# A change to a kernel

A Trainium2 kernel in raw Bass. Each change is traced through the code before it is run; then its result is given, and at the end why.

## The inputs

From the reference program:

~~~python
kernel_name = 'mk_flamingo_gated_d1_seqx_r4_378b94'
~~~

The reference program's inputs, by name, type and shape:

~~~text
x: float32 [16, 256, 256]
ctx_1024: float32 [16, 256, 256]
g_xattn: float32 [1]
g_ffn: float32 [1]
L0_xattn_gamma_media: float32 [256]
L0_xattn_beta_media: float32 [256]
L0_xattn_gamma_lat: float32 [256]
L0_xattn_beta_lat: float32 [256]
L0_xattn_Wq: float32 [256, 1024]
L0_xattn_bq: float32 [1024]
L0_xattn_Wkv: float32 [256, 2048]
L0_xattn_bkv: float32 [2048]
L0_xattn_Wo: float32 [1024, 256]
L0_xattn_bo: float32 [256]
L0_ffn_Wg: float32 [256, 8]
L0_ffn_bg: float32 [8]
L0_ffn_W1: float32 [8, 256, 1024]
L0_ffn_b1: float32 [8, 1024]
L0_ffn_W2: float32 [8, 1024, 256]
L0_ffn_b2: float32 [8, 256]
~~~

## The kernel

This version passes the check below. Parts that the changes do not touch are left out, as marked.

~~~python
from contextlib import ExitStack
import concourse.bass as bass
from concourse import mybir
F32 = mybir.dt.float32
F32R = mybir.dt.float32r
I32 = mybir.dt.int32
U32 = mybir.dt.uint32
ALU = mybir.AluOpType
ACT = mybir.ActivationFunctionType
AX_X = mybir.AxisListType.X
P = 128
B, T, D = 16, 256, 256
H, DH = 8, 128
INNER = H * DH
KEYS = 2 * T
E, F, TOP = 8, 1024, 2
# ... lines 17 to 19 left out
KD = D // P
TT = T // P
JT = KEYS // P
STEPS = B * H
TOKENS = B * T
TOK_TILES = TOKENS // P
PAIRS = TOKENS * TOP
SUB = 2
TILE = SUB * P
# ... lines 29 to 38 stand in the diff
LISTS = E * LIST_TILES + LATE_SUB
HALF = INNER // 2
FT = F // P
PB = 2
PAIR_N = FT // PB
PAIR_W = PB * P
N_PAIRS = N_TILES * PAIR_N
N_RAW, N_PH, N_HS, N_HT, N_XT, N_XG, N_YO = 2, 3, 2, 3, 2, 2, 2
N_W1S = PAIR_N
LAG = 2
LEAD = 2
# ... lines 50 to 56 left out
E_STEP = 5
W_STEP = 6
# ... lines 59 to 66 stand in the diff
    for i in range(STEPS + 2):
        units = []
# ... lines 69 to 85 left out
    after = [(kind, B - 1) for kind in "tgr"]
# ... lines 87 to 89 left out
        self.eng, self.sem, self.n = eng, sem, 0
    def mark(self, instruction):
        self.n += 1
        instruction.then_inc(self.sem, 1)
    def wait(self):
        self.eng.wait_ge(self.sem, self.n)
# ... lines 96 to 100 left out
def build(nc, A):
    before, steps, after = plan_units()
    order = before + [u for s in steps for u in s] + after
    number = {u: n for n, u in enumerate(order)}
# ... lines 105 to 108 left out
    with ExitStack() as top:
        def sem(name):
            return top.enter_context(nc.semaphore(name))
        def alloc(stack, name, shape, dt=F32):
            return stack.enter_context(nc.sbuf_tensor(name, shape, dt))
# ... lines 114 to 116 left out
        ident = alloc(top, "ident", [P, P])
        iota8 = alloc(top, "iota8", [P, E])
        lane = alloc(top, "lane", [P, 1])
        lists = dict(
            ids=alloc(top, "ids", [P, TOK_TILES]),
# ... lines 122 to 127 stand in the diff
            slot=alloc(top, "slot", [P, N_SUB], I32),
            wcol=alloc(top, "wcol", [P, N_SUB]),
            wjunk=alloc(top, "wjunk", [P, E]),
            warm=alloc(top, "warm", [P, E]),
# ... lines 132 to 138 stand in the diff
            begin=alloc(top, "begin", [P, E + 1]),
        )
# ... lines 141 to 143 left out
        with ExitStack() as second:
            w2_raw = alloc(second, "w2_raw", [P, E, FT, D])
        with ExitStack() as third:
            work = dict(
# ... lines 148 to 160 stand in the diff
            work.update(
                yo=[alloc(third, f"yo{i}", [P, SUB, D]) for i in range(N_YO)],
                b2=alloc(third, "b2", [P, E * D]),
            )
            w1_raw = {1: alloc(third, "w1_raw1", [P, KD, F])}
# ... lines 166 to 168 left out
            work.update(
                xg=[[alloc(third, f"xg{i}_{s}", [P, ROW]) for s in range(SUB)] for i in range(N_XG)],
# ... lines 171 to 174 left out
        dram = dict(
            xhat=nc.dram_tensor("xhat_rows", (TOKENS + P, ROW), F32, kind="Internal").ap(),
            lists=nc.dram_tensor("expert_lists", (LISTS, P), F32, kind="Internal").ap(),
        )
# ... lines 179 to 220 left out
def layer(nc, programs, A, sem, alloc, space, early, step, work, lists, ident, iota8, lane, dram,
# ... lines 222 to 226 left out
    with ExitStack() as ctx:
# ... lines 228 to 276 left out
        ones = late("ones", [P, P])
        start = late("start", [P, E])
        counts = late("counts", [P, 2, E, TT])
        total = late("total", [P, E])
# ... lines 281 to 283 left out
        by_place = late("by_place", [P, E, E])
        tiles_i = late("tiles_i", [P, E], I32)
        tiles = late("tiles", [P, E])
        length = late("length", [P, E + 1])
        end = late("end", [P, E + 1])
        zero = late("zero", [P, E + 1])
        offset = late("offset", [P, E + 1])
# ... lines 291 to 303 left out
        rs_a = sb("rs_a", [P, 4])
# ... lines 305 to 316 stand in the diff
                return banks.enter_context(nc.psum_tensor(name, [P, 512], F32))
# ... lines 318 to 329 left out
        order = before + [u for s in steps for u in s] + after
# ... lines 331 to 354 left out
        s_pthi, s_ptlo = sem("pt_hi"), sem("pt_lo")
# ... lines 356 to 361 left out
        s_x2st = [sem(f"x2_stored{i}") for i in range(2)]
        s_rowst = [sem(f"rows_stored{i}") for i in range(2)]
        s_pad, s_listed, s_row = sem("padding_rows"), sem("listed"), sem("row_ready")
        s_padz, s_chosen, s_place, s_routing = sem("padding_zero"), sem("chosen"), sem("places"), sem("routing_consts")
        s_dve, s_pool = sem("dve_self"), sem("pool_self")
        s_early, s_early_names, s_early_token = sem("home_known"), sem("early_names_in"), sem("early_tokens")
        s_w1 = [sem(f"w1_in{i}") for i in range(N_RAW)]
        s_w2 = [sem(f"w2_in{i}") for i in range(E)]
        s_b1, s_b2, s_home_b2 = sem("b1_in"), sem("b2_in"), sem("home_b2_in")
        s_g = [sem(f"gathered{i}") for i in range(N_XG)]
# ... lines 372 to 406 stand in the diff
        def wait_read(eng, unit):
            eng.wait_ge(s_aread if unit[0] in "zt" else s_read, read_number[unit] + 1)
# ... lines 409 to 438 left out
        def _(sp):
# ... lines 440 to 484 left out
            def load_w2(at):
                e = read_int(sp, order_i, at, E - 1)
                sp.dma_start(w2_raw[:, at, :, :],
                             A["L0_ffn_W2"][bass.ds(e, 1), :, :].rearrange("o (g p) d -> p (o g) d", p=P))\
                    .then_inc(s_w2[at], 16)
            def load_w1(t):
                e = expert_of(sp, t)
                sp.dma_start(w1_raw[w1_at(t)[0]][:, :, :],
                             A["L0_ffn_W1"][bass.ds(e, 1), :, :].rearrange("o (k p) f -> p (o k) f", p=P))\
                    .then_inc(s_w1[w1_at(t)[0]], 16)
# ... lines 495 to 505 stand in the diff
                load_w2(1)
            for b in range(B):
# ... lines 508 to 521 stand in the diff
                    load(b + 3)
# ... lines 523 to 536 stand in the diff
        def _(pool):
            own = Later(pool, s_pool)
            pool.memset(ident[:, :], 0.0).then_inc(s_ident0, 1)
# ... lines 540 to 590 left out
            def routing_constants():
# ... lines 592 to 595 left out
                pool.memset(ones[:, :], 1.0).then_inc(s_routing, 1)
# ... lines 597 to 599 left out
                own.wait()
                pool.affine_select(out=below[:, :], in_=below[:, :], compare_op=ALU.is_gt, fill=0.0,
                                   base=0, pattern=[[1, P]], channel_multiplier=-1).then_inc(s_routing, 1)
            def list_tokens(b):
# ... lines 604 to 610 stand in the diff
                        pool.indirect_dma_start(
                            out=dram["lists"].rearrange("l (p o) -> (l p) o", o=1),
                            out_offset=bass.IndirectOffsetOnAxis(ap=place[:, q:q + 1].bitcast(U32), axis=0),
                            in_=ids[:, TT * b + t:TT * b + t + 1], in_offset=None,
                        ).then_inc(s_listed, 16)
            def split_kv(c):
                wait_read(pool, ("z", (c, KD - 1)))
                if c >= 2:
                    pool.wait_ge(s_full, number["q", H * (c - 1) - 1] + 1)
# ... lines 620 to 631 left out
            def gather(t, s):
                if t >= N_XG:
                    pool.wait_ge(s_px, t - N_XG + 1)
                    pool.wait_ge(s_w, SUB * (t - N_XG + 1))
                u = SUB * t + s
                source = dram["xhat"][0:EARLY_B * T, :] if t < EARLY else dram["xhat"]
                pool.indirect_dma_start(
                    out=xg[t % N_XG][s][:, :], out_offset=None, in_=source,
                    in_offset=bass.IndirectOffsetOnAxis(ap=token[:, u:u + 1].bitcast(U32), axis=0),
                ).then_inc(s_g[t % N_XG], 16)
            def scatter(t, s):
                u = SUB * t + s
                pool.wait_ge(s_yo, u + 1)
                if u:
                    pool.wait_ge(s_add, 16 * u)
                else:
                    for i in range(2):
                        pool.wait_ge(s_x2st[i], 16 * (B // 2))
                pool.indirect_dma_start(
# ... lines 651 to 664 stand in the diff
            routing_constants()
            prepare_a(1)
            for i in range(STEPS + 2):
# ... lines 668 to 680 left out
                if i == GATHER_STEP:
                    pool.wait_ge(s_early_token, 1)
                    for k in range(2):
                        pool.wait_ge(s_rowst[k], 16 * (EARLY_B // 2))
                if GATHER_STEP <= i < GATHER_STEP + N_XG:
                    for s in range(SUB):
                        gather(i - GATHER_STEP, s)
# ... lines 688 to 716 stand in the diff
        def _(act):
# ... lines 718 to 752 left out
            def hi_x(t):
                act.wait_ge(s_px, t + 1)
                if t >= N_XT:
                    act.wait_ge(s_ph, PAIR_N * (t - N_XT + 1))
# ... lines 757 to 763 stand in the diff
            def w1_hi(n):
                t, j = divmod(n, PAIR_N)
                buffer, filled = w1_at(t)
                act.wait_ge(s_w1[buffer], 16 * filled)
                if n >= N_W1S:
                    act.wait_ge(s_ph, n - N_W1S + 1)
                act.activation(w1s[n % N_W1S][0][:, :, :], w1_raw[buffer][:, :, j * PAIR_W:(j + 1) * PAIR_W],
                               ACT.Copy).then_inc(s_w1hi, 1)
            def silu(n, e):
                j = n % PAIR_N
                act.wait_ge(s_ph, n + 1)
                if n >= N_HS:
                    act.wait_ge(s_hlo, n - N_HS + 1)
                for g in range(PB):
                    last = act.activation(hs[n % N_HS][:, g, :], ph[n % N_PH][:, g * TILE:(g + 1) * TILE], ACT.Silu,
                                          bias=b1t[:, bass.ds(e * FT + (PB * j + g), 1)])
                last.then_inc(s_silu, 1)
            def hi_h(n):
                act.wait_ge(s_silu, n + 1)
                if n >= N_HT:
                    act.wait_ge(s_l2, n - N_HT + 1)
                act.activation(ht[n % N_HT][0][:, :, :], hs[n % N_HS][:, :, :], ACT.Copy).then_inc(s_hhi, 1)
# ... lines 786 to 797 left out
            for i in range(STEPS + 2):
                units = [u for u in steps[i] if u in hi_number]
                if 1 <= i <= STEPS:
                    for t in range(2):
                        act.wait_ge(s_turn, 2 * (i - 1) + t + 1)
# ... lines 803 to 809 stand in the diff
                if i < STEPS:
                    exp(i, 0)
                    exp(i, 1)
# ... lines 813 to 851 stand in the diff
                while piece < w2_by(n):
                    w2_hi(piece)
                    piece += 1
        @program("tensor")
        def _(pe):
            def unit(kind, at):
# ... lines 858 to 928 left out
            def out_proj(n):
                b, h = n // H, n % H
                wait_read(pe, ("o", n))
                if h == 0 and b:
                    pe.wait_ge(s_projr, b)
                for t in range(TT):
                    last = product(pe, proj[:, t * D:(t + 1) * D], [s[:, t * P:(t + 1) * P] for s in ot[n % 2]],
                                   [s[:, h, :] for s in wo], h == 0 and t == 0, h == H - 1,
                                   skip_group_check=True)
                if h == H - 1:
                    last.then_inc(s_proj, 1)
            def turn_x(t):
                pe.wait_ge(s_g[t % N_XG], 16 * SUB * (t // N_XG + 1))
                if t >= 3:
                    pe.wait_ge(s_xlo, t - 1)
                for k in range(KD):
                    for s in range(SUB):
                        last = pe.transpose(turned_bank(t)[:, (k * SUB + s) * P:(k * SUB + s + 1) * P],
                                            xg[t % N_XG][s][:, k * P:(k + 1) * P], ident[:, :])
                last.then_inc(s_px, 1)
            def hidden(n):
# ... lines 950 to 955 left out
                for g in range(PB):
                    for k in range(KD):
                        last = product(pe, ph[n % N_PH][:, g * TILE:(g + 1) * TILE],
                                       [s[:, k, g * P:(g + 1) * P] for s in w1s[n % N_W1S]],
                                       [s[:, k, :] for s in xt[t % N_XT]], k == 0, k == KD - 1)
                last.then_inc(s_ph, 1)
# ... lines 962 to 979 stand in the diff
                        last = product(pe, py[t % 2][:, s * D:(s + 1) * D],
                                       [h[:, g, s * P:(s + 1) * P] for h in ht[n % N_HT]], right,
                                       j == 0 and g == 0 and s == 0, j == PAIR_N - 1 and g == PB - 1,
                                       skip_group_check=True)
# ... lines 984 to 994 stand in the diff
                    weights_split(pe, u[0])
                unit(*u)
            for i in range(STEPS + 2):
                if i == 1:
# ... lines 999 to 1041 stand in the diff
            def moments(name, tiles, mv, done, used, turn, at=0):
                dve.wait_ge(used, turn)
                for n, t in enumerate(tiles, at):
                    own.mark(dve.bn_stats(stats[name][:, n, :], t))
                own.wait()
# ... lines 1047 to 1160 left out
            def maximum(n):
# ... lines 1162 to 1164 left out
                own.wait()
                dve.tensor_scalar(nbias[:, n % 2, :], smax[:, n % 2, :], -SCALE, None, ALU.mult).then_inc(s_max, 1)
            def reciprocal_sum(n):
                dve.wait_ge(s_exp, TT * (n + 1))
                dve.reciprocal(rsum[:, n % 2, :], ssum[:, n % 2, :]).then_inc(s_rsum, 1)
            def find_home():
# ... lines 1171 to 1193 stand in the diff
                    own.wait()
                own.wait()
# ... lines 1196 to 1200 left out
                                     ALU.logical_shift_right))
                do(dve.tensor_copy(tiles[:, :], tiles_i[:, :]))
# ... lines 1203 to 1209 stand in the diff
                own.mark(dve.tensor_tensor(jump[:, :], offset[:, 1:E + 1], offset[:, 0:E], ALU.subtract))
                do(dve.tensor_scalar(gone[:, :], end[:, 0:E], lane[:, 0:1], None, ALU.is_le))
                own.mark(dve.scalar_tensor_tensor(out=by_place[:, 0, 0:E], in0=gone[:, :], scalar=1.0, in1=jump[:, :],
                                                  op0=ALU.mult, op1=ALU.mult, accum_out=skipped[:, :]))
                do(dve.scalar_tensor_tensor(out=by_place[:, 1, 0:E - 1], in0=gone[:, 0:E - 1], scalar=1.0,
                                            in1=gone[:, 0:E - 1], op0=ALU.mult, op1=ALU.mult,
# ... lines 1216 to 1241 stand in the diff
                dve.tensor_tensor(lo[:, :, :], turned_bank(t)[:, :].rearrange("p (k t) -> p k t", k=KD),
                                  hi[:, :, :].bitcast(F32), ALU.subtract).then_inc(s_xlo, 1)
            def w1_lo(n):
                t, j = divmod(n, PAIR_N)
                dve.wait_ge(s_w1hi, w1_number(n) + 1)
                hi, lo = w1s[n % N_W1S]
# ... lines 1248 to 1254 stand in the diff
                dve.wait_ge(s_hhi, n + 1)
                hi, lo = ht[n % N_HT]
                dve.tensor_tensor(lo[:, :, :], hs[n % N_HS][:, :, :], hi[:, :, :].bitcast(F32), ALU.subtract)\
                    .then_inc(s_hlo, 1)
            def take_weights(t):
                dve.wait_ge(s_g[t % N_XG], 16 * SUB * (t // N_XG + 1))
                for s in range(SUB):
# ... lines 1262 to 1280 stand in the diff
                    dve.wait_ge(s_add, 16 * SUB * (t - N_YO + 1))
                dve.tensor_tensor(yo[t % N_YO][:, :, :], py[t % 2][:, :].rearrange("p (s d) -> p s d", s=SUB),
                                  bias.unsqueeze(1).to_broadcast([P, SUB, D]), ALU.add).then_inc(s_pyr, 1)
# ... lines 1284 to 1310 left out
            for i in range(STEPS + 2):
# ... lines 1312 to 1314 left out
                if 1 <= i <= STEPS:
                    for t in range(2):
                        dve.wait_ge(s_pthi, 2 * (i - 1) + t + 1)
                        dve.tensor_tensor(pt[1][:, 2 * t:2 * t + 2, :],
# ... lines 1319 to 1324 stand in the diff
                if i < STEPS:
# ... lines 1326 to 1337 left out
                            part(b - 1)
# ... lines 1339 to 1388 stand in the diff
_INS = ['x', 'ctx_1024', 'g_xattn', 'g_ffn', 'L0_xattn_gamma_media', 'L0_xattn_beta_media', 'L0_xattn_gamma_lat',
# ... lines 1390 to 1405 left out
~~~

## The check

Each version is built for the chip and then run in the instruction-level simulator with its race detector on. The run must end, and the outputs must be finite and agree with the reference within bounds. A version can fail by a data race, a semaphore race, a deadlock, NaN or inf, wrong values, a read of memory that it has not written, or a refusal by the build. The simulator fills memory that was never written with NaN and refuses most reads of bytes that still belong to an earlier tile.

## Change 1, to the kernel above

~~~diff
--- before.py
+++ after.py
@@ -29,10 +29,12 @@
 N_TILES = (PAIRS + E * (TILE - 1)) // TILE
 N_SUB = N_TILES * SUB
 ROW = D + E
-EARLY = 3
+HOME_TILES = (3, 2)
+EARLY = sum(HOME_TILES)
 EARLY_B = 14
-HOME_TILES = EARLY + 1
-assert EARLY_B * T * TOP // E > EARLY * TILE
+assert EARLY_B * T * TOP // E > HOME_TILES[0] * TILE
+assert -(-EARLY_B * T * (TOP - 1) // (E - 1)) >= HOME_TILES[1] * TILE
+HOME_SUB = [n * SUB for n in HOME_TILES]
 EARLY_SUB = EARLY * SUB
 LATE_SUB = N_SUB - EARLY_SUB
 LIST_TILES = TOKENS // P
@@ -59,8 +61,9 @@
 L_STEP = 7
 HOME_STEP = EARLY_B * H + H
 GATHER_STEP = HOME_STEP + 2
-W1_STEP = HOME_STEP + 3
-W2_STEPS = {STEPS - 3: (0, 1), STEPS - 2: (2, 3), STEPS - 1: (4, 5), STEPS: (6, 7)}
+W1_STEP = HOME_STEP + 2
+W2_STEPS = {STEPS - 1: (0, 1), STEPS: (2, 3)}
+NAMES_PAIR = 14
 def plan_units():
     before = [("z", (0, k)) for k in range(KD)] + [("k", 0), ("q", 0)] + [("v", (0, w)) for w in range(JT)]
     steps = []
@@ -122,6 +125,7 @@
             place=alloc(top, "place", [P, TOP * TT], I32),
             row=alloc(top, "row", [P, 1], I32),
             rowslot=alloc(top, "rowslot", [P, 1]),
+            rowexp=alloc(top, "rowexp", [P, 1]),
             token=alloc(top, "token", [P, N_SUB], I32),
             early_names=alloc(top, "early_names", [P, EARLY_SUB]),
             expert=alloc(top, "expert", [P, N_SUB], I32),
@@ -132,7 +136,7 @@
             b1t=alloc(top, "b1t", [P, E * FT]),
             most=alloc(top, "most", [P, 8]),
             most_at=alloc(top, "most_at", [P, 8], U32),
-            home=alloc(top, "home", [P, 1]),
+            home=alloc(top, "home", [P, 2]),
             order_f=alloc(top, "order_f", [P, E]),
             order_i=alloc(top, "order_i", [P, E], I32),
             is_place=alloc(top, "is_place", [P, E, E]),
@@ -148,13 +152,11 @@
                 w2=[alloc(third, f"w2_{s}", [P, E, FT, D], F32R) for s in ("lo", "hi")][::-1],
                 hs=[alloc(third, f"hs{i}", [P, PB, TILE]) for i in range(N_HS)],
                 names=alloc(third, "names", [P, P]),
-                home_b2=alloc(third, "home_b2", [P, D]),
-                slotf=alloc(third, "slotf", [P, LATE_SUB]),
-                slotm=alloc(third, "slotm", [P, LATE_SUB]),
+                home_b2=alloc(third, "home_b2", [P, 2, D]),
                 expf=alloc(third, "expf", [P, LATE_SUB]),
-                diag=alloc(third, "diag", [P, LATE_SUB]),
+                diag=alloc(third, "diag", [P, 2, LATE_SUB]),
             )
-            used = 4 * (P + D + 4 * LATE_SUB)
+            used = 4 * P + 8 * D + -(-4 * LATE_SUB // 32) * 32 + -(-8 * LATE_SUB // 32) * 32
             space(third, "unused_ot", 4 * NARROW - used)
             ht = {i: [alloc(third, f"ht{i}_{s}", [P, PB, TILE], F32R) for s in pair] for i in range(1, N_HT)}
             xt = {1: [alloc(third, f"xt1_{s}", [P, KD, TILE], F32R) for s in pair]}
@@ -305,12 +307,12 @@
         rs_b = sb("rs_b", [P, TT])
         pad_ids = sb("pad_ids", [P, P])
         x2, rows = [x2_0, x2_1], [rows0, rows1]
-        (ids, place, row, rowslot, token, early_names, expert, slot, wcol, wjunk, warm, b1t, most, most_at, home, order_f,
+        (ids, place, row, rowslot, rowexp, token, early_names, expert, slot, wcol, wjunk, warm, b1t, most, most_at, home, order_f,
          order_i, is_place, begin) = (lists[n] for n in (
-             "ids", "place", "row", "rowslot", "token", "early_names", "expert", "slot", "wcol", "wjunk", "warm", "b1t",
+             "ids", "place", "row", "rowslot", "rowexp", "token", "early_names", "expert", "slot", "wcol", "wjunk", "warm", "b1t",
              "most", "most_at", "home", "order_f", "order_i", "is_place", "begin"))
-        (w2, hs, names, home_b2, slotf, slotm, expf, diag, ht, xt, yo, b2, w1_raw, xg, w1s, w2_raw) = (
-            work[n] for n in ("w2", "hs", "names", "home_b2", "slotf", "slotm", "expf", "diag", "ht", "xt", "yo", "b2",
+        (w2, hs, names, home_b2, expf, diag, ht, xt, yo, b2, w1_raw, xg, w1s, w2_raw) = (
+            work[n] for n in ("w2", "hs", "names", "home_b2", "expf", "diag", "ht", "xt", "yo", "b2",
                               "w1_raw", "xg", "w1s", "w2_raw"))
         with ExitStack() as banks:
             def bank(name):
@@ -372,35 +374,40 @@
         s_diag, s_names, s_turned, s_token, s_tables = (
             sem("row_slots"), sem("names_in"), sem("names_turned"), sem("token_ready"), sem("tables"))
         s_w1hi, s_w1lo = sem("w1_hi"), sem("w1_lo")
-        s_w2hi, s_w2lo, s_w2hi_pool, s_w2lo_pool = sem("w2_hi"), sem("w2_lo"), sem("w2_hi_pool"), sem("w2_lo_pool")
+        s_w2hi, s_w2lo = sem("w2_hi"), sem("w2_lo")
         s_px, s_xhi, s_xlo = sem("x_turned"), sem("xt_hi"), sem("xt_lo")
         s_ph, s_silu, s_hhi, s_hlo = sem("hidden"), sem("hidden_act"), sem("ht_hi"), sem("ht_lo")
         s_l2, s_pyr, s_w, s_yo, s_add = sem("y_pair"), sem("y_read"), sem("w_ready"), sem("y_out"), sem("added")
         s_warm = sem("table_warm")
-        N_HOME_READY = 3
-        N_BEGIN = 5
+        N_HOME_READY = 4
         N_TABLES = 3
-        POOL_PLACE = 2
-        W2_ORDER = [1, 0] + [s for s in range(2, E) if s != POOL_PLACE]
-        HOME_W2 = W2_ORDER.index(0) * PAIR_N
-        W2_PIECES = len(W2_ORDER) * PAIR_N
-        W2_BEFORE = 2 * PAIR_N
+        W2_PIECES = E * PAIR_N
+        W2_BEFORE = PAIR_N
         def w2_by(n):
-            return W2_BEFORE + min(W2_PIECES - W2_BEFORE, n + max(0, n - 6))
+            return W2_BEFORE + min(W2_PIECES - W2_BEFORE, n + max(0, n - 12))
         def w2_piece(at, j):
             blocks = slice(PB * j, PB * (j + 1))
             return w2_raw[:, at, blocks, :], w2[0][:, at, blocks, :], w2[1][:, at, blocks, :]
         def w1_at(t):
-            if t < HOME_TILES:
+            if t < HOME_TILES[0]:
                 return 0, 1
-            i, k = (t - HOME_TILES) % N_RAW, (t - HOME_TILES) // N_RAW
-            return i, k + 1 + (i == 0)
+            if t < EARLY:
+                return 0, 2
+            i, k = (t - EARLY) % N_RAW, (t - EARLY) // N_RAW
+            return i, k + 1 + (2 if i == 0 else 0)
         def w1_number(n):
-            return n % PAIR_N if n < HOME_TILES * PAIR_N else n - (HOME_TILES - 1) * PAIR_N
+            t, j = divmod(n, PAIR_N)
+            if t < EARLY:
+                return j + (PAIR_N if t >= HOME_TILES[0] else 0)
+            return n - (EARLY - 2) * PAIR_N
+        def splits_w1(n):
+            return n < N_PAIRS and n // PAIR_N in [0, HOME_TILES[0]] + list(range(EARLY, N_TILES))
+        def home_of(t):
+            return int(t >= HOME_TILES[0])
         def read_int(eng, tensor, column, top):
             return eng.value_load(tensor[0:1, column:column + 1], min_val=0, max_val=top)
         def expert_of(eng, t):
-            return read_int(eng, order_i, 0, E - 1) if t < HOME_TILES else read_int(eng, expert, SUB * t, E - 1)
+            return read_int(eng, order_i, home_of(t), E - 1) if t < EARLY else read_int(eng, expert, SUB * t, E - 1)
         N_ROUTING = 5
         N_PAD = 2 + -(-LISTS // P)
         N_AFFINE, N_BIAS, N_SMALL = 4, 3, 4
@@ -495,11 +502,12 @@
             def load_home():
                 sp.wait_ge(s_early, N_HOME_READY)
                 sp.wait_ge(s_listed, 16 * TOP * TT * EARLY_B)
-                e = read_int(sp, order_i, 0, E - 1)
+                by_expert = dram["lists"][0:E * LIST_TILES, :].rearrange("(e l) p -> e l p", e=E)
                 with nc.allow_non_contiguous_dma(reason="tokens on the partitions"):
-                    sp.dma_start(early_names[:, :], dram["lists"][0:E * LIST_TILES, :]
-                                 .rearrange("(e l) p -> e l p", e=E)[bass.ds(e, 1), 0:EARLY_SUB, :]
-                                 .rearrange("o l p -> p (o l)")).then_inc(s_early_names, 16)
+                    for i, n in enumerate(HOME_SUB):
+                        e = read_int(sp, order_i, i, E - 1)
+                        sp.dma_start(early_names[:, i * HOME_SUB[0]:i * HOME_SUB[0] + n],
+                                     by_expert[bass.ds(e, 1), 0:n, :].rearrange("o l p -> p (o l)"))                            .then_inc(s_early_names, 16)
                 load_w1(0)
                 sp.wait_ge(s_kvt, B)
                 load_w2(0)
@@ -508,14 +516,17 @@
                 if b == EARLY_B:
                     load_home()
                 if b == B - 1:
+                    sp.wait_ge(s_w1lo, PAIR_N)
+                    load_w1(HOME_TILES[0])
                     for kind in "kqv":
                         sp.wait_ge(s_full, max(number[u] for u in number if u[0] == kind) + 1)
                     for at in range(2, E):
                         load_w2(at)
                     sp.wait_ge(s_proj, B)
-                    e = read_int(sp, order_i, 0, E - 1)
-                    sp.dma_start(home_b2[:, :], A["L0_ffn_b2"][bass.ds(e, 1), :].rearrange("o d -> (o d)")
-                                 .partition_broadcast(P)).then_inc(s_home_b2, 16)
+                    for i in range(2):
+                        e = read_int(sp, order_i, i, E - 1)
+                        sp.dma_start(home_b2[:, i, :], A["L0_ffn_b2"][bass.ds(e, 1), :].rearrange("o d -> (o d)")
+                                     .partition_broadcast(P)).then_inc(s_home_b2, 16)
                 sp.wait_ge(s_x2, b + 1)
                 sp.dma_start(ov[b], x2[b % 2][:, :, :]).then_inc(s_x2st[b % 2], 16)
                 if b + 3 < B:
@@ -523,14 +534,14 @@
                 sp.wait_ge(s_rows, b + 1)
                 sp.dma_start(rv[b], rows[b % 2][:, :, :]).then_inc(s_rowst[b % 2], 16)
             sp.wait_ge(s_tables, N_TABLES)
-            sp.wait_ge(s_w1lo, PAIR_N)
-            load_w1(HOME_TILES)
+            sp.wait_ge(s_w1lo, 2 * PAIR_N)
+            load_w1(EARLY)
             for i in range(2):
                 sp.wait_ge(s_x2st[i], 16 * (B // 2))
                 sp.wait_ge(s_rowst[i], 16 * (B // 2))
-            load_w1(HOME_TILES + 1)
+            load_w1(EARLY + 1)
             sp.dma_start(b2[:, :], A["L0_ffn_b2"].rearrange("e d -> (e d)").partition_broadcast(P)).then_inc(s_b2, 16)
-            for t in range(HOME_TILES + N_RAW, N_TILES):
+            for t in range(EARLY + N_RAW, N_TILES):
                 sp.wait_ge(s_w1lo, w1_number(PAIR_N * (t - N_RAW)) + PAIR_N)
                 load_w1(t)
         @program("gpsimd")
@@ -604,7 +615,7 @@
                 pool.wait_ge(s_place, b + 1)
                 pool.wait_ge(s_pad, 16 * N_PAD)
                 if b >= EARLY_B:
-                    pool.wait_ge(s_early_names, 16)
+                    pool.wait_ge(s_early_names, 32)
                 for k in range(TOP):
                     for t in range(TT):
                         q = k * TT + t
@@ -651,14 +662,6 @@
                     out=A["out"], out_offset=bass.IndirectOffsetOnAxis(ap=token[:, u:u + 1].bitcast(U32), axis=0),
                     in_=yo[t % N_YO][:, s, :], in_offset=None, compute_op=ALU.add,
                 ).then_inc(s_add, 16)
-            def split_w2():
-                pool.wait_ge(s_w2[POOL_PLACE], 16)
-                pool.wait_ge(s_ptlo, 2 * STEPS)
-                for j in range(PAIR_N):
-                    raw, hi, lo = w2_piece(POOL_PLACE, j)
-                    pool.tensor_copy(hi, raw).then_inc(s_w2hi_pool, 1)
-                    pool.wait_ge(s_w2hi_pool, j + 1)
-                    pool.tensor_tensor(lo, raw, hi.bitcast(F32), ALU.subtract).then_inc(s_w2lo_pool, 1)
             prepare_a(0)
             prepare_b(0)
             lo_weights(pool, "pool", "v")
@@ -688,29 +691,25 @@
             for s in range(SUB):
                 gather(2, s)
             norm_rows(B - 1)
-            split_w2()
-            list_tokens(B - 1)
-            scatter(0, 0)
-            pool.wait_ge(s_row, 1)
-            pool.wait_ge(s_listed, 16 * TOP * TT * B)
-            pool.indirect_dma_start(
-                out=names[0:LATE_SUB, 0:P], out_offset=None, in_=dram["lists"],
-                in_offset=bass.IndirectOffsetOnAxis(ap=row[0:LATE_SUB, :].bitcast(U32), axis=0),
-            ).then_inc(s_names, 16)
-            scatter(0, 1)
-            pool.wait_ge(s_rowst[1], 16 * (B // 2))
-            pool.wait_ge(s_token, 1)
-            for s in range(SUB):
-                gather(EARLY, s)
-            scatter(1, 0)
-            for s in range(SUB):
-                gather(EARLY + 1, s)
-            for t in range(EARLY, N_TILES + 1):
-                scatter(t - 2, 1)
+            for t in range(1, N_TILES + 1):
+                if t >= 2:
+                    scatter(t - 2, 1)
+                if t + N_XG == EARLY:
+                    pool.wait_ge(s_rowst[1], 16 * (B // 2))
+                    pool.wait_ge(s_token, 1)
                 if t + N_XG < N_TILES:
                     for s in range(SUB):
                         gather(t + N_XG, s)
+                if t == 2:
+                    pool.wait_ge(s_row, 1)
+                    pool.wait_ge(s_listed, 16 * TOP * TT * B)
+                    pool.indirect_dma_start(
+                        out=names[0:LATE_SUB, 0:P], out_offset=None, in_=dram["lists"],
+                        in_offset=bass.IndirectOffsetOnAxis(ap=row[0:LATE_SUB, :].bitcast(U32), axis=0),
+                    ).then_inc(s_names, 16)
                 scatter(t - 1, 0)
+                if t == 1:
+                    list_tokens(B - 1)
             scatter(N_TILES - 1, 1)
             pool.wait_ge(s_add, 16 * N_SUB)
         @program("scalar")
@@ -757,7 +756,7 @@
                 act.activation(xt[t % N_XT][0][:, :, :], turned_bank(t)[:, :].rearrange("p (k t) -> p k t", k=KD),
                                ACT.Copy).then_inc(s_xhi, 1)
             def w2_hi(q):
-                at, j = W2_ORDER[q // PAIR_N], q % PAIR_N
+                at, j = divmod(q, PAIR_N)
                 raw, hi, _ = w2_piece(at, j)
                 act.wait_ge(s_w2[at], 16)
                 act.activation(hi, raw, ACT.Copy).then_inc(s_w2hi, 1)
@@ -803,7 +802,8 @@
                         act.activation(pt[0][:, 2 * t:2 * t + 2, :],
                                        turn[t][:, :].rearrange("p (j i) -> p j i", j=2), ACT.Copy).then_inc(s_pthi, 1)
                 if i == STEPS:
-                    act.activation(warm[:, :], iota8[:, :], ACT.Silu).then_inc(s_warm, 1)
+                    silu(0, e)
+                    hi_h(0)
                 for u in units:
                     if u[0] == "k":
                         hi_part(*u)
@@ -813,39 +813,40 @@
                 for u in units:
                     if u[0] != "k":
                         hi_part(*u)
+                if W1_STEP <= i < W1_STEP + PAIR_N:
+                    w1_hi(i - W1_STEP)
                 for u in steps[i]:
                     if u[0] in "zt":
                         read_unit(*u)
                 if i % H == E_STEP and 1 <= i // H < B:
                     exp_gap(i // H - 1)
-                if W1_STEP <= i < W1_STEP + PAIR_N:
-                    w1_hi(i - W1_STEP)
+                if i == STEPS - 1:
+                    hi_x(0)
+                    e = expert_of(act, 0)
+                    act.wait_ge(s_b1, 16 * E)
+                    act.wait_ge(s_x2st[0], 16 * (B // 2))
+                    act.wait_ge(s_rowst[0], 16 * (B // 2))
+                    act.activation(warm[:, :], iota8[:, :], ACT.Silu).then_inc(s_warm, 1)
                 for q in W2_STEPS.get(i, ()):
                     w2_hi(q)
-                if i == STEPS - 1:
-                    hi_x(0)
-            e = expert_of(act, 0)
-            act.wait_ge(s_b1, 16 * E)
-            act.wait_ge(s_x2st[0], 16 * (B // 2))
-            act.wait_ge(s_rowst[0], 16 * (B // 2))
             piece = W2_BEFORE
-            for n in range(N_PAIRS):
+            for n in range(1, N_PAIRS):
                 t, j = divmod(n, PAIR_N)
-                if t >= HOME_TILES and j == 0:
+                if (t == HOME_TILES[0] or t >= EARLY) and j == 0:
                     e = expert_of(act, t)
-                if n + LEAD >= HOME_TILES * PAIR_N and n + LEAD < N_PAIRS:
+                if splits_w1(n + LEAD):
                     w1_hi(n + LEAD)
-                if n == 1:
+                if n == 2:
                     hi_x(1)
-                if n == EARLY * PAIR_N:
+                if n == EARLY * PAIR_N - 1:
                     hi_x(EARLY)
                 if j == 2 and t >= 1 and t + 1 < N_TILES and t + 1 != EARLY:
                     hi_x(t + 1)
-                if n == 3:
+                if n == 4:
                     read_unit("t", B - 1)
                 silu(n, e)
                 hi_h(n)
-                if n == 4:
+                if n == 6:
                     exp_gap(B - 1)
                     act.wait_ge(s_warm, 1)
                     act.activation(warm[:, :], iota8[:, :], ACT.Silu).then_inc(s_warm, 1)
@@ -962,18 +963,17 @@
             def out(n, at):
                 t, j = divmod(n, PAIR_N)
                 pe.wait_ge(s_hlo, n + 1)
-                if n == 0:
-                    pe.wait_ge(s_w2lo, HOME_W2 + PAIR_N)
-                if n == HOME_TILES * PAIR_N:
+                if n in (0, HOME_TILES[0] * PAIR_N):
+                    pe.wait_ge(s_w2lo, (home_of(t) + 1) * PAIR_N)
+                if n == (EARLY + 1) * PAIR_N:
                     pe.wait_ge(s_w2lo, W2_PIECES)
-                    pe.wait_ge(s_w2lo_pool, PAIR_N)
                 if n == PAIR_N:
                     pe.wait_ge(s_projr, B)
                 if j == 0 and t >= 2:
                     pe.wait_ge(s_pyr, t - 1)
                 for g in range(PB):
-                    if t < HOME_TILES:
-                        right = [s[:, 0, PB * j + g, :] for s in w2]
+                    if t < EARLY:
+                        right = [s[:, home_of(t), PB * j + g, :] for s in w2]
                     else:
                         right = [s[:, bass.ds(at, 1), PB * j + g, :].rearrange("p o d -> p (o d)") for s in w2]
                     for s in range(SUB):
@@ -984,11 +984,11 @@
                 last.then_inc(s_l2, 1)
             def turn_names():
                 pe.wait_ge(s_names, 16)
-                pe.wait_ge(s_diag, 1)
+                pe.wait_ge(s_diag, 2)
                 pe.transpose(routing[:, 0:LATE_SUB], names[0:LATE_SUB, 0:P], ident[0:LATE_SUB, 0:LATE_SUB])\
                     .then_inc(s_turned, 1)
-                pe.matmul(routing[:, P:P + LATE_SUB], ones[0:LATE_SUB, :], diag[0:LATE_SUB, 0:LATE_SUB],
-                          start=True, stop=True).then_inc(s_turned, 1)
+                pe.matmul(routing[:, P:P + 2 * LATE_SUB], ones[0:LATE_SUB, :],
+                          diag[0:LATE_SUB, :, :].rearrange("p c r -> p (c r)"), start=True, stop=True)                    .then_inc(s_turned, 1)
             pe.wait_ge(s_ident, 1)
             for u in before:
                 if u[0] != "z":
@@ -999,43 +999,48 @@
                     weights_split(pe, "o")
                 if i < STEPS:
                     scores(i)
+                if i == STEPS:
+                    hidden(0)
                 if 1 <= i <= STEPS:
                     turn_probs(i - 1)
+                if STEPS - 1 <= i <= STEPS:
+                    out_proj(i - 2)
+                if i == STEPS - 1:
+                    wait_read(pe, order[number["o", STEPS - 1] - 2])
+                    turn_x(0)
                 if i == STEPS:
-                    hidden(0)
+                    hidden(1)
                 for u in steps[i]:
                     if u[0] in "kqov":
                         unit(*u)
-                if 2 <= i <= STEPS + 1:
+                if i == STEPS:
+                    hidden(2)
+                if 2 <= i < STEPS - 1 or i == STEPS + 1:
                     out_proj(i - 2)
                 for u in steps[i]:
                     if u[0] in "ztgr":
                         unit(*u)
-                if i == STEPS - 1:
-                    turn_x(0)
-            at = {t: 0 for t in range(HOME_TILES)}
-            for n in range(1, N_PAIRS + LAG):
+            turn_x(1)
+            out(0, 0)
+            at = {t: None for t in range(EARLY)}
+            for n in range(3, N_PAIRS + LAG):
                 t, j = divmod(n, PAIR_N)
                 if n < N_PAIRS:
-                    if t >= HOME_TILES and j == 0:
+                    if t >= EARLY and j == 0:
                         at[t] = read_int(pe, slot, SUB * t, E - 1)
-                    if j == 1 and t + 1 < N_TILES and t + 1 != EARLY:
+                    if (j == 1 and t + 1 < N_TILES and t + 1 != EARLY) or n == EARLY * PAIR_N - 1:
                         turn_x(t + 1)
-                    if n == EARLY * PAIR_N:
-                        out(n - 2, at[t - 1])
-                        turn_x(EARLY)
-                        out(n - 1, at[t - 1])
                     hidden(n)
-                if n == 3:
+                if n == 4:
                     unit("t", B - 1)
-                if n == EARLY * PAIR_N - 1:
+                if n == 7:
+                    unit("r", B - 1)
+                if n == NAMES_PAIR:
                     turn_names()
-                if n >= LAG and n - LAG not in (EARLY * PAIR_N - 2, EARLY * PAIR_N - 1):
+                if n >= LAG:
                     out(n - LAG, at[(n - LAG) // PAIR_N])
-                if n == 3:
+                if n == 4:
                     unit("g", B - 1)
-                if n == 4:
-                    unit("r", B - 1)
         @program("vector")
         def _(dve):
             own = Later(dve, s_dve)
@@ -1171,23 +1176,28 @@
                 def do(instruction):
                     own.mark(instruction)
                     own.wait()
-                do(dve.scalar_tensor_tensor(out=total[:, :], in0=iota8[:, :], scalar=-float(LIST_TILES * P),
+                do(dve.scalar_tensor_tensor(out=total[:, :], in0=iota8[:, :], scalar=-float(LIST_TILES * P) - 1 / 16,
                                             in1=start[:, :], op0=ALU.mult, op1=ALU.add))
                 do(dve.max(most[:, :], total[:, :]))
                 do(dve.max_index(most_at[:, :], most[:, :], total[:, :]))
-                dve.tensor_copy(home[:, :], most_at[:, 0:1]).then_inc(s_early, 1)
+                dve.tensor_copy(home[:, :], most_at[:, 0:2]).then_inc(s_early, 1)
                 dve.wait_ge(s_early, 1)
-                do(dve.tensor_scalar(total[:, :], iota8[:, :], 1.0, None, ALU.subtract))
-                do(dve.scalar_tensor_tensor(out=order_f[:, :], in0=total[:, :], scalar=home[:, 0:1], in1=total[:, :],
+                own.mark(dve.tensor_tensor(end[:, 0:1], home[:, 0:1], home[:, 1:2], ALU.min))
+                own.mark(dve.tensor_tensor(end[:, 1:2], home[:, 0:1], home[:, 1:2], ALU.max))
+                do(dve.tensor_scalar(total[:, :], iota8[:, :], 2.0, None, ALU.subtract))
+                do(dve.scalar_tensor_tensor(out=offset[:, 0:E], in0=total[:, :], scalar=end[:, 0:1], in1=total[:, :],
                                             op0=ALU.is_ge, op1=ALU.add))
-                dve.tensor_copy(order_f[:, 0:1], home[:, :]).then_inc(s_early, 1)
+                do(dve.scalar_tensor_tensor(out=order_f[:, :], in0=offset[:, 0:E], scalar=end[:, 1:2],
+                                            in1=offset[:, 0:E], op0=ALU.is_ge, op1=ALU.add))
+                dve.tensor_copy(order_f[:, 0:2], home[:, :]).then_inc(s_early, 1)
                 dve.wait_ge(s_early, 2)
                 dve.tensor_copy(order_i[:, :], order_f[:, :]).then_inc(s_early, 1)
-                own.mark(dve.tensor_tensor(is_place[:, :, :], iota8[:, :].unsqueeze(1).to_broadcast([P, E, E]),
-                                           order_f[:, :].unsqueeze(2).to_broadcast([P, E, E]), ALU.is_equal))
+                dve.tensor_tensor(is_place[:, :, :], iota8[:, :].unsqueeze(1).to_broadcast([P, E, E]),
+                                  order_f[:, :].unsqueeze(2).to_broadcast([P, E, E]), ALU.is_equal).then_inc(s_early, 1)
                 own.mark(dve.memset(begin[:, E:E + 1], float(E * LIST_TILES)))
                 do(dve.tensor_scalar(begin[:, 0:E], order_f[:, :], float(LIST_TILES), None, ALU.mult))
-                own.mark(dve.tensor_scalar(begin[:, 0:1], begin[:, 0:1], float(EARLY_SUB), None, ALU.add))
+                for i, n in enumerate(HOME_SUB):
+                    own.mark(dve.tensor_scalar(begin[:, i:i + 1], begin[:, i:i + 1], float(n), None, ALU.add))
             def find_rows():
                 def do(instruction):
                     own.mark(instruction)
@@ -1203,7 +1213,9 @@
                 do(dve.scalar_tensor_tensor(out=tiles[:, :], in0=order_f[:, :], scalar=-float(LIST_TILES // SUB),
                                             in1=tiles[:, :], op0=ALU.mult, op1=ALU.add))
                 do(dve.tensor_scalar(length[:, 0:E], tiles[:, :], float(SUB), None, ALU.mult))
-                do(dve.tensor_scalar(length[:, 0:1], length[:, 0:1], float(EARLY_SUB), None, ALU.subtract))
+                for i, n in enumerate(HOME_SUB):
+                    own.mark(dve.tensor_scalar(length[:, i:i + 1], length[:, i:i + 1], float(n), None, ALU.subtract))
+                own.wait()
                 do(dve.tensor_tensor_scan(end[:, :], length[:, :], zero[:, :], 0.0, ALU.add, ALU.add))
                 do(dve.tensor_tensor(offset[:, :], begin[:, :], length[:, :], ALU.add))
                 do(dve.tensor_tensor(offset[:, :], offset[:, :], end[:, :], ALU.subtract))
@@ -1216,26 +1228,20 @@
                                             accum_out=rowslot[:, :]))
                 dve.scalar_tensor_tensor(out=row[:, :], in0=skipped[:, :], scalar=offset[:, 0:1], in1=lane[:, :],
                                          op0=ALU.add, op1=ALU.add).then_inc(s_row, 1)
-                dve.tensor_scalar(diag[0:LATE_SUB, :], ident[0:LATE_SUB, 0:LATE_SUB], rowslot[0:LATE_SUB, 0:1], None,
-                                  ALU.mult).then_inc(s_diag, 1)
+                do(dve.scalar_tensor_tensor(out=by_place[:, 2, 0:E], in0=iota8[:, :], scalar=rowslot[:, 0:1],
+                                            in1=order_f[:, :], op0=ALU.is_equal, op1=ALU.mult,
+                                            accum_out=rowexp[:, :]))
+                for i, of_row in enumerate((rowslot, rowexp)):
+                    dve.tensor_scalar(diag[0:LATE_SUB, i, :], ident[0:LATE_SUB, 0:LATE_SUB], of_row[0:LATE_SUB, 0:1],
+                                      None, ALU.mult).then_inc(s_diag, 1)
             def take_tokens():
                 dve.wait_ge(s_turned, 2)
                 dve.tensor_copy(token[:, EARLY_SUB:N_SUB], routing[:, 0:LATE_SUB]).then_inc(s_token, 1)
             def fill_tables():
-                def do(instruction):
-                    own.mark(instruction)
-                    own.wait()
-                dve.tensor_copy(slot[:, EARLY_SUB:N_SUB], routing[:, P:P + LATE_SUB]).then_inc(s_tables, 1)
-                do(dve.tensor_copy(slotf[:, :], routing[:, P:P + LATE_SUB]))
-                do(dve.tensor_scalar(slotm[:, :], slotf[:, :], 1.0, None, ALU.subtract))
-                do(dve.scalar_tensor_tensor(out=expf[:, :], in0=slotm[:, :], scalar=home[:, 0:1], in1=slotm[:, :],
-                                            op0=ALU.is_ge, op1=ALU.add))
-                do(dve.tensor_scalar(slotf[:, :], slotf[:, :], 0.0, None, ALU.is_equal))
-                do(dve.scalar_tensor_tensor(out=slotm[:, :], in0=slotf[:, :], scalar=home[:, 0:1], in1=slotf[:, :],
-                                            op0=ALU.mult, op1=ALU.add))
-                dve.tensor_tensor(expf[:, :], expf[:, :], slotm[:, :], ALU.add).then_inc(s_tables, 1)
-                dve.wait_ge(s_tables, 2)
-                dve.tensor_copy(expert[:, EARLY_SUB:N_SUB], expf[:, :]).then_inc(s_tables, 1)
+                places, experts = (routing[:, P + i * LATE_SUB:P + (i + 1) * LATE_SUB] for i in range(2))
+                dve.tensor_copy(expert[:, EARLY_SUB:N_SUB], experts).then_inc(s_tables, 1)
+                dve.tensor_copy(slot[:, EARLY_SUB:N_SUB], places).then_inc(s_tables, 1)
+                dve.tensor_copy(expf[:, :], experts).then_inc(s_tables, 1)
             def lo_x(t):
                 dve.wait_ge(s_xhi, t + 1)
                 hi, lo = xt[t % N_XT]
@@ -1248,7 +1254,7 @@
                 dve.tensor_tensor(lo[:, :, :], w1_raw[w1_at(t)[0]][:, :, j * PAIR_W:(j + 1) * PAIR_W],
                                   hi[:, :, :].bitcast(F32), ALU.subtract).then_inc(s_w1lo, 1)
             def w2_lo(q):
-                raw, hi, lo = w2_piece(W2_ORDER[q // PAIR_N], q % PAIR_N)
+                raw, hi, lo = w2_piece(*divmod(q, PAIR_N))
                 dve.wait_ge(s_w2hi, q + 1)
                 dve.tensor_tensor(lo, raw, hi.bitcast(F32), ALU.subtract).then_inc(s_w2lo, 1)
             def lo_h(n):
@@ -1262,19 +1268,20 @@
                     u = SUB * t + s
                     if u:
                         dve.wait_ge(s_w, u)
-                    mine = home[:, 0:1] if t < EARLY else expf[:, u - EARLY_SUB:u - EARLY_SUB + 1]
+                    i = home_of(t)
+                    mine = home[:, i:i + 1] if t < EARLY else expf[:, u - EARLY_SUB:u - EARLY_SUB + 1]
                     dve.scalar_tensor_tensor(out=wjunk[:, :], in0=iota8[:, :], scalar=mine,
                                              in1=xg[t % N_XG][s][:, D:ROW], op0=ALU.is_equal, op1=ALU.mult,
                                              accum_out=wcol[:, u:u + 1]).then_inc(s_w, 1)
             def finish(t):
                 dve.wait_ge(s_l2, PAIR_N * (t + 1))
-                if t < HOME_TILES:
+                if t < EARLY:
                     if t == 0:
-                        dve.wait_ge(s_home_b2, 16)
-                    bias = home_b2[:, :]
+                        dve.wait_ge(s_home_b2, 32)
+                    bias = home_b2[:, home_of(t), :]
                 else:
                     e = expert_of(dve, t)
-                    if t == HOME_TILES:
+                    if t == EARLY:
                         dve.wait_ge(s_b2, 16)
                     bias = b2[:, bass.ds(e * D, D)]
                 if t >= N_YO:
@@ -1319,6 +1326,8 @@
                                           turn[t][:, :].rearrange("p (j i) -> p j i", j=2),
                                           pt[0][:, 2 * t:2 * t + 2, :].bitcast(F32), ALU.subtract)\
                             .then_inc(s_ptlo, 1)
+                if i == STEPS:
+                    lo_h(0)
                 for u in steps[i]:
                     if u[0] in "kq":
                         read_unit(*u)
@@ -1339,50 +1348,47 @@
                 if i == HOME_STEP:
                     find_home()
                 if i == GATHER_STEP - 1:
-                    dve.wait_ge(s_early_names, 16)
+                    dve.wait_ge(s_early_names, 32)
                     dve.tensor_copy(token[:, 0:EARLY_SUB], early_names[:, :]).then_inc(s_early_token, 1)
                 if W1_STEP <= i < W1_STEP + PAIR_N:
                     w1_lo(i - W1_STEP)
+                if i == STEPS - 1:
+                    lo_x(0)
                 for q in W2_STEPS.get(i, ()):
                     w2_lo(q)
                 if i == STEPS - 1:
-                    lo_x(0)
                     take_weights(0)
-            lo_h(0)
+                    take_weights(1)
             residual(B - 1)
+            lo_h(1)
             piece = W2_BEFORE
-            for n in range(1, N_PAIRS + PAIR_N):
+            for n in range(2, N_PAIRS + PAIR_N):
                 t, j = divmod(n, PAIR_N)
-                if n + LEAD >= HOME_TILES * PAIR_N and n + LEAD < N_PAIRS:
+                if splits_w1(n + LEAD):
                     w1_lo(n + LEAD)
-                if n == 4:
+                if n == 2:
+                    lo_x(1)
+                if (j == 2 and t >= 1 and t + 1 < N_TILES and t + 1 != EARLY) or n == EARLY * PAIR_N - 1:
+                    lo_x(t + 1)
+                    take_weights(t + 1)
+                if n == 7:
                     read_unit("r", B - 1)
                     find_places(B - 1)
-                if n == 1:
-                    lo_x(1)
-                if n == EARLY * PAIR_N - 1:
+                if n == NAMES_PAIR:
                     take_tokens()
-                if n == EARLY * PAIR_N:
-                    fill_tables()
-                    lo_x(EARLY)
-                    take_weights(EARLY)
-                if j == 2 and t >= 1 and t + 1 < N_TILES and t + 1 != EARLY:
-                    lo_x(t + 1)
-                    take_weights(t + 1)
                 if n < N_PAIRS:
                     lo_h(n)
-                if n == 1:
-                    take_weights(1)
-                if n == 3:
+                if n == 4:
                     read_unit("g", B - 1)
                     largest(B - 1)
                     choose(B - 1)
-                if n == 5:
+                if n == 8:
                     find_rows()
+                    weigh(B - 1)
+                if n == NAMES_PAIR:
+                    fill_tables()
                 if j == 2 and t >= 1:
                     finish(t - 1)
-                if n == 6:
-                    weigh(B - 1)
                 while piece < w2_by(n):
                     w2_lo(piece)
                     piece += 1
~~~

### Trace

1. Hunks in order.
- Constants: `HOME_TILES = (3, 2)`, `EARLY` 5, `HOME_SUB` [6, 4], `EARLY_SUB` 10, `LATE_SUB` 78-10 = 68; W1 and W2 steps, `NAMES_PAIR` 14.
- Buffers: `rowexp` added, `home` [P,2], `home_b2` [P,2,D], `diag` [P,2,68]; `slotf`, `slotm` dropped.
- Semaphores: pool W2 pair dropped; `N_HOME_READY` 4; new `w2_by`, `w1_at`, `w1_number`, `splits_w1`.
- SP: two name DMAs, second home W1 load, two `home_b2` DMAs.
- Pool: `split_w2` gone, tail loop rewritten.
- ACT: `silu(0)`, `hi_h(0)` into step 128; warm and its waits into 127.
- PE: `turn_x(0)`, `hidden(0..2)`, `out_proj`, `out(0)`, t/g/r and names moved.
- DVE: two homes, `find_rows`, `fill_tables`, order of the tail.

2. Does the home choice hold? `scalar=-float(LIST_TILES * P) - 1 / 16` makes the eight values distinct; the magnitude is about 2^15 with four fraction bits, so fp32 is exact. The first assert is 896 > 768, the second 512 >= 512. `order_f` takes i-2, adds one if at least the smaller home, then one if at least the larger: the remaining experts in order. Columns 0 and 1 are then overwritten. Both `end` marks are covered by the following `do`.

3. `s_early` reaches 1 (home), 2 (`order_f`), 3 (`order_i`), 4 (`is_place`). SP waits 4, and only DVE increments. The `begin` marks are covered by the next `own.wait`.

4. Early names: columns 0:6 and 6:10, each adding 16. Both consumers wait 32, the full total of two DMAs, so no partial count can satisfy them. The Trainium skill warns that intermediate values of a shared DMA semaphore prove nothing; here only the sum is used. `home_b2` is the same: `dve.wait_ge(s_home_b2, 32)`.

5. W1 numbering. Tiles 0-2 use buffer 0 fill 1, tiles 3-4 fill 2, tile 5 gives (0, 3), tile 6 (1, 1), tile 7 (0, 4). SP issues buffer-0 loads in that order: 0, 3, 5, 7. `w1_number`: n=12 gives 4, n=20 gives 8. Reuse of raw buffer 0 is guarded by `s_w1lo` 4, then 8. Split of n=12 occurs at trip 10 and waits `s_ph` 9, so `hidden(8)` has finished with that slot.

6. W2. Steps 127 and 128 split place 0, pieces 0-3; the old code also split place 0 at those steps. Place 1 is complete by trip 4, since `w2_by(4)` is 8; `out(12)` waits 8. `w2_by(20)` is 4+28 = 32, and `out(24)` waits 32. Is tile 5 (`out(20)` to `out(23)`) reading an unsplit slot? Those trips use `bass.ds(at, 1)` with no full wait. The top expert has at least 896 tokens, so it owns at least four tiles, three of them early; the first late tile is therefore always place 0, split since step 128. The run-time address is safe.

7. Removed pool wait on `s_ptlo`: place 2 is now written by ACT after step 128, where ACT waits `s_turn` 256; DVE writes lo after `s_w2hi`. ACT's pool-side sibling waits are all gone from PE too, and `s_w2lo` counts all 32 pieces.

8. Step 127 on ACT: can the new waits deadlock? `s_x2st[0]` and `s_rowst[0]` need batch 14. `exp_gap(14)` runs at ACT step 125, weighing at `W_STEP` is DVE step 126, and SP at b=14 waits only on earlier work. Nothing printed there depends on ACT after this wait. The issuer of `s_b1` is left out.

9. Step 128. PE: `hidden(0)`, `turn_probs(127)`, `out_proj(126)`, `hidden(1)`. ACT waits `s_turn`, then `silu(0)` waits `s_ph` 1. DVE's `lo_h(0)` waits `s_hhi`, then reads units. `out_proj(126)` needs the o(126) read, which at worst follows `lo_h(0)`; that needs `hidden(0)` and `turn_probs(127)`, both ahead on PE. No cycle. Whether `hs[0]` covers attention data still read by o(127), and which banks `ph[1]`, `ph[2]` replace, lies in the omitted layout and in the omitted head of `hidden`.

10. `turn_x(0)` now precedes the step's units, with `wait_read(pe, order[number["o", STEPS - 1] - 2])` added. The bank map is omitted.

11. Pool tail by hand. t=1: `gather(3)` waits `s_px` 2, `s_w` 4 (`take_weights(1)` at step 127); `scatter(0,0)` waits `finish(0)` at trip 6; `list_tokens(15)` waits trip 7. t=2: `scatter(0,1)`, `gather(4)`, names after `s_row` (trip 8) and all `s_listed`; `scatter(1,0)`. t=3: `s_token`, then `gather(5)`. PE at trip 14 does `turn_names`; DVE at 14 needs `turn_x(4)` (PE 13) and `s_turned`, both reachable. `finish(2)` at 14 waits `s_add` 32, from `scatter(0,*)`. `finish(3)` at 18 waits 64, from `scatter(1,*)`, which precedes `gather(5)`. Last trip: t=39 scatters (37,1), (38,0), then (38,1); 78 in all. No cycle.

12. `fill_tables` dropped its wait, and `expf` becomes a scalar pointer in `take_weights(5)` at trip 19. The Trainium skill says DVE program order alone does not make this safe. `s_w` 10 comes from `take_weights(4)`, issued before `expf`, so that wait does not close it. `finish(3)` at trip 18 does: `s_l2` 16 follows `out(15)`, which waits `s_hlo` 16 from DVE's trip 15, after `expf` on a strict FIFO. PE reads `slot` at trip 20 after `out(17)` waited `s_hlo` 18; ACT reads `expert` after the same kind of wait. SP waits `s_tables` 3.

13. Names matmul: 136 columns from 128 to 264 in a 512-column bank. Its start flag clears bits, not the transposed data, as the skill states for PSUM. K = 68 with `ones` and `diag` filled under `s_diag` 2. `by_place[:, 2, 0:E]` is row 2 of eight; `rowslot` is at most 7 and `rowexp` picks the matching order entry.

14. The tail units: t and g at trip 4, r at 7. ACT reads t before `silu(4)`, DVE reads g after `lo_h(4)`, and `exp_gap` at 6 and weighing at 8 follow. Their bank map is omitted, and no printed line puts r on a turned bank.

15. Weighing: counts, indices and waits close. The riskiest new access is `expf` as a scalar, closed by `dve.wait_ge(s_l2, PAIR_N * (t + 1))` in `finish(3)`. The residual doubt is a race from the early `silu(0)` and `hidden(1..2)` in omitted memory. The forecast is a pass.

Verdict before the run: it passes the check (chance of passing: 64 in 100).

### Result

The version failed with a data race.

~~~text
RaceCondition: Single-core race (core 0)
READ(w1_raw0) without proper synchronization with prior op WRITE(w1_raw0) that updates w1_in0 to 32, but this READ only waited on w1_in0 >= 16. The prior op is SDMA packets on HWDGE queue of SP (qSPDynamicHW) engines 0,1,2,3,4,5,6,7,8,9,10,11,12,13,14,15 (#100 on engine 0).
Prior Instruction I-293 :  SP DMACopy out=[dt.float32@w1_raw0_set:[[2048, 128], [1024, 2], [1, 1024]], R64[SP_bcreg0_lo:SP_bcreg0_hi]] in=[dt.float32@in_L0_ffn_W1_set:R[SP_tmp_291][[1024, 128], [131072, 2], [1, 1024]], R64[SP_bcreg0_lo:SP_bcreg0_hi]] queue=qSPDynamicHW mode=Copy oob_is_err=True cce_op=AluOpType.bypass single_packet=False ant_dge_precooked=True  update:S[w1_in0]+=16
Current Instruction I-5249 : ACT Activation wait:S[w1_in0]>=16 out=[dt.float32r@w1s3_hi_set:[[512, 128], [1, 512]]] in=[dt.float32@w1_raw0_set+768:[[2048, 128], [1024, 2], [1, 256]], 0, 1, 0] func=ActivationFunctionType.Copy  update:S[w1_hi]++1
~~~

## Trying a fix

The message sets ACT's copy into `w1s3_hi` from `w1_raw0+768`, waiting `w1_in0>=16`, against SP's DMA that raises `w1_in0` to 32. That DMA is `load_w1(HOME_TILES[0])`. Offset 768 is 3 * PAIR_W, and fill 1 means a tile below 3, so the copy is `w1_hi(3)`. It already ran at step `W1_STEP + 3`, before `s_w1lo` 4 released the buffer. The new `splits_w1` lists tile 0, and ACT's tail now starts at n = 1: `splits_w1(1 + LEAD)` is true, so piece 3 is split again. DVE's tail starts at n = 2 and asks about 4, tile 1, so it has no twin. The repeat also puts `s_w1hi` one ahead and may put the second home's weights into `w1s[3]`. The repair must keep tile 0 out of the tail's rule. Waiting for 32 would only install wrong weights, and `splits_w1` serves both engines.

~~~diff
--- before.py
+++ after.py
@@ -402,5 +402,5 @@
             return n - (EARLY - 2) * PAIR_N
         def splits_w1(n):
-            return n < N_PAIRS and n // PAIR_N in [0, HOME_TILES[0]] + list(range(EARLY, N_TILES))
+            return n < N_PAIRS and n // PAIR_N in [HOME_TILES[0]] + list(range(EARLY, N_TILES))
         def home_of(t):
             return int(t >= HOME_TILES[0])
~~~

Tile 0 is split only at steps 122 to 125. The tails of ACT and DVE then both split 12 to 15 and everything from 20, so `s_w1hi` and `s_w1lo` agree with `w1_number`, and fill 2 is read only after 32. No space or new wait is added. The remaining risk is a second fault that this one hid, in the early `silu(0)`, the moved banks or the reordered tail, whose layout is partly left out. A pass is more likely than not. Chance of passing: 66 in 100.

The patched version passed the check.

The run confirms that with tile 0 out of `splits_w1` the program passes; the patched version was not run on a chip. The patch cures the fault: the duplicate split is gone, no wait is added, and both homes and the later splits stay. The doubts about early `silu(0)`, moved banks and the reordered tail met no failure here. The pass does not test the predicted wrong weights or early count.

## Why change 1 failed

The counts in `w1_number` hold only if each W1 piece is split once per fill, and a refill is safe only if every reader of the old fill comes before what SP waited for. Before the change, `n + LEAD >= HOME_TILES * PAIR_N` kept the tail off the home pieces.

A chip would be exposed too (not run): no printed wait orders the refill against the reread. Slot 3's hi may take the second home's weights, or a mixture, while its lo stays from the first. The count that is one ahead meets DVE's wait for piece 12 before ACT has split it, and the repeated piece 3 skips the `s_ph` wait because n < `N_W1S`.

The trace in hindsight. Step 5 went wrong. It followed the true line "Split of n=12 occurs at trip 10" and did not evaluate `splits_w1` on ACT's first trip, n=1. It assumed that the predicate selected only pieces not yet split. Its line "Reuse of raw buffer 0 is guarded by `s_w1lo` 4, then 8" further assumed that no reader of the first fill followed the fourth lo split.

Both assumptions could be tested on printed lines: the split under `if W1_STEP <= i < W1_STEP + PAIR_N`, and the first trips of ACT's and DVE's tails, which start one apart.

Step 15's "counts, indices and waits close" was therefore false as well: the `s_w1hi` count and the `s_w1[0]` wait do not close. It placed its doubt on omitted memory, while the fault stood in printed lines. The recounted 39 tiles, 78 scatters and `w2_by(20)` = 32 hold.

To carry over. When a predicate over piece numbers replaces a lower bound in a look-ahead loop, evaluate it at the first trip on each engine, and check that no piece already produced before the loop is produced again and that producer and consumer counts still agree.
